# A change to a kernel

A Trainium2 kernel in Tile for eight cores. Each change is traced through the code before it is run; then its result is given, and at the end why.

## The inputs

From the reference program:

~~~python
kernel_name = 'mk_xattn_ffn_d1_seqx_r8_5b2e82'
~~~

The reference program's inputs, by name, type and shape, before any split over the cores:

~~~text
x: bfloat16 [16, 128, 128]
ctx_1024: bfloat16 [16, 128, 128]
L0_xattn_Wq: bfloat16 [128, 128]
L0_xattn_bq: bfloat16 [128]
L0_xattn_Wk: bfloat16 [128, 128]
L0_xattn_bk: bfloat16 [128]
L0_xattn_Wv: bfloat16 [128, 128]
L0_xattn_bv: bfloat16 [128]
L0_xattn_Wo: bfloat16 [128, 128]
L0_xattn_bo: bfloat16 [128]
L0_ffn_w1: bfloat16 [4, 128, 512]
L0_ffn_b1: bfloat16 [4, 512]
L0_ffn_w2: bfloat16 [4, 512, 128]
L0_ffn_b2: bfloat16 [4, 128]
L0_ffn_wr: bfloat16 [128, 4]
L0_ffn_br: bfloat16 [4]
~~~

## The kernel

This version passes the check below.

~~~python
import numpy as np
import concourse.bass as bass
import concourse.tile as tile
from concourse import mybir
BF = mybir.dt.bfloat16
F32 = mybir.dt.float32
ALU = mybir.AluOpType
ACT = mybir.ActivationFunctionType
AX = mybir.AxisListType
ET = mybir.EngineType
R8 = float(1.0 / np.sqrt(8.0))
EPS = 1e-5
CSH = 0.25
def input_shard_spec():
    sh = (("core_a", "core_b", "hbm"), None, None)
    return {"x": sh, "ctx_1024": sh}
def _bc(ap, axis, n):
    a = ap.unsqueeze(axis)
    shape = list(a.shape)
    shape[axis] = n
    return a.broadcast_to(shape)
def kernel(tc, ins, outs):
    nc = tc.nc
    out = outs[0]
    g = lambda n: ins[n]
    with (
        tc.sbuf_pool(name="sb", bufs=1) as sb,
        tc.psum_pool(name="ps", bufs=2) as ps,
    ):
        with tc.manual_schedule(engines={ET.Activation, ET.DVE, ET.PE, ET.SP, ET.Pool}):
            o_sb = body(tc, nc, g, sb, ps)
        every = [sb.tile([128, 8, 128], BF, name=f"every{b}") for b in range(2)]
        with tc.collective(replica_groups=[list(range(8))], shared_outs=[e[:] for e in every], sems=2) as cc:
            incs = [cc.remote_dma_broadcast_einops(every[b][:], o_sb[b][:], remote_sem=cc.sems[b], repeat="R p f -> S p R f") for b in range(2)]
            for b in range(2):
                cc.wait_inc(cc.sems[b], incs[b], acquire=[every[b][:]])
        for b in range(2):
            nc.sync.dma_start(out=out[:, :, :].rearrange("(r b) s d -> b s r d", b=2)[b], in_=every[b][:])
def body(tc, nc, g, sb, ps):
    V, S, PE, GP = nc.vector, nc.scalar, nc.tensor, nc.gpsimd
    def T(shape, name, dt=BF):
        return sb.tile(shape, dt, name=name)
    def P(tag, name, dt=F32):
        return ps.tile([128, 512 if dt == F32 else 1024], dt, name=name, tag=tag)
    def mm(o, l, r, start=False, stop=True):
        PE.matmul(o, l, r, start=start, stop=stop, skip_group_check=True)
    x_sb, c_sb = T([128, 2, 128], "x_sb"), T([128, 2, 128], "c_sb")
    wq, wk, wv, wo = (T([128, 128], n) for n in ("wq", "wk", "wv", "wo"))
    w1, w2 = T([128, 4, 512], "w1"), T([128, 16, 128], "w2")
    wr = T([128, 4], "wr")
    bqk = T([128, 2], "bqk")
    b1p, b2p, rowp = T([128, 512], "b1p"), T([128, 128], "b2p"), T([128, 264], "rowp")
    bvp, bop, brp = rowp[:, 0:128], rowp[:, 128:256], rowp[:, 256:260]
    D = nc.sync.dma_start
    D(out=wq[:], in_=g("L0_xattn_Wq")[:, :])
    S.dma_start(out=c_sb[:], in_=g("ctx_1024")[:, :, :].rearrange("b s d -> s b d"))
    D(out=x_sb[:], in_=g("x")[:, :, :].rearrange("b s d -> s b d"))
    S.dma_start(out=wk[:], in_=g("L0_xattn_Wk")[:, :])
    D(out=bqk[:, 1:2], in_=g("L0_xattn_bk")[:].unsqueeze(1))
    D(out=bqk[:, 0:1], in_=g("L0_xattn_bq")[:].unsqueeze(1))
    S.preload_act_table_set("natural_log_exp_and_others")
    sh = T([128, 160], "sh")
    ident = sh[:, 15:143]
    blk = T([128, 16], "blk")
    msk = T([128, 16, 16], "msk")
    kte, kto = T([128, 2, 144], "kte"), T([128, 2, 144], "kto")
    row0 = T([128, 128], "row0")
    ee = T([128, 4, 128], "ee")
    gbp = T([128, 16, 128], "gbp")
    nmk = T([128, 4, 4, 4], "nmk")
    one, on4, cen = T([128, 128], "one"), T([128, 128], "on4"), T([128, 128], "cen")
    lg = T([128, 2, 8], "lg", F32)
    mhalf, eps, ve = T([128, 1], "mhalf", F32), T([128, 1], "eps", F32), T([128, 2], "ve", F32)
    zz = T([128, 128], "zz")
    V.memset(zz[:], 0.0)
    V.memset(sh[:], 0.0)
    V.memset(blk[:], 1.0)
    V.memset(msk[:], 0.0)
    V.memset(ee[:], 0.0)
    V.memset(eps[:], EPS)
    V.memset(kte[:], 0.0)
    V.memset(kto[:], 0.0)
    V.memset(rowp[:], 0.0)
    V.memset(row0[:], 0.0)
    V.memset(row0[0:1, :], 1.0)
    V.memset(b1p[:], 0.0)
    GP.affine_select(out=sh[:], in_=sh[:], pattern=[[-1, 160]], compare_op=ALU.not_equal, fill=1.0, base=15, channel_multiplier=1)
    GP.affine_select(out=blk[:], in_=blk[:], pattern=[[-8, 16]], compare_op=ALU.is_ge, fill=0.0, base=0, channel_multiplier=1)
    GP.affine_select(out=blk[:], in_=blk[:], pattern=[[8, 16]], compare_op=ALU.is_ge, fill=0.0, base=7, channel_multiplier=-1)
    GP.affine_select(out=msk[:], in_=msk[:], pattern=[[-1, 16], [0, 16]], compare_op=ALU.is_ge, fill=-1.0e30, base=0, channel_multiplier=1)
    GP.affine_select(out=ee[:], in_=ee[:], pattern=[[-1, 4], [0, 128]], compare_op=ALU.not_equal, fill=1.0 / (128 * CSH), base=0, channel_multiplier=1)
    GP.tensor_scalar(out=cen[:], in0=ident, scalar1=-1.0 / 128, scalar2=None, op0=ALU.add)
    blkq = T([128, 16], "blkq")
    GP.tensor_scalar(out=blkq[:], in0=blk[:], scalar1=bqk[:, 0:1], scalar2=R8, op0=ALU.mult, op1=ALU.mult)
    GP.memset(mhalf[:], -0.5)
    GP.memset(on4[:], -CSH)
    GP.memset(one[:], 1.0)
    GP.memset(lg[:], -1.0e30)
    GP.memset(b2p[:], 0.0)
    GP.memset(nmk[:], 1.0)
    D(out=w1[:], in_=g("L0_ffn_w1")[:, :, :].rearrange("e d h -> d e h"))
    D(out=wv[:], in_=g("L0_xattn_Wv")[:, :])
    D(out=bvp[0:1, :], in_=g("L0_xattn_bv")[:].unsqueeze(0))
    D(out=b1p[0:4, :], in_=g("L0_ffn_b1")[:, :])
    D(out=wo[:], in_=g("L0_xattn_Wo")[:, :])
    D(out=bop[0:1, :], in_=g("L0_xattn_bo")[:].unsqueeze(0))
    D(out=w2[:], in_=g("L0_ffn_w2")[:, :, :].rearrange("e (j h) d -> h (e j) d", j=4))
    D(out=wr[:], in_=g("L0_ffn_wr")[:, :])
    D(out=brp[0:1, :], in_=g("L0_ffn_br")[:].unsqueeze(0))
    D(out=b2p[0:4, :], in_=g("L0_ffn_b2")[:, :])
    ws = T([128, 1], "ws", F32)
    wqc = T([128, 128], "wqc")
    V.tensor_reduce(out=ws[:], in_=wq[:], axis=AX.X, op=ALU.add)
    V.scalar_tensor_tensor(out=wqc[:], in0=ws[:].broadcast_to([128, 128]), scalar=-1.0 / 128, in1=wq[:], op0=ALU.mult, op1=ALU.add)
    cT, xT = T([128, 2, 128], "cT"), T([128, 2, 128], "xT")
    wkT, wvT, wqT, woT = (T([128, 128], n) for n in ("wkT", "wvT", "wqT", "woT"))
    st1 = T([128, 2, 6], "st1", F32)
    mv1 = T([128, 2, 2], "mv1", F32)
    ln1 = T([128, 2], "ln1", F32)
    std1, rst1 = T([128, 2], "std1", F32), T([128, 2], "rst1", F32)
    dmy = P("o", "dmy")
    def warm(n, t):
        for _ in range(n):
            mm(t[:, 384:512], zz[:], zz[:], start=True)
    warm(24, dmy)
    wq_p = P("tr", "wq_p", BF)
    PE.transpose(wq_p[:, 0:128], wqc[:], ident)
    S.copy(wqT[:], wq_p[:, 0:128])
    cT_p = P("tr", "cT_p", BF)
    for b in range(2):
        PE.transpose(cT_p[:, b * 128:(b + 1) * 128], c_sb[:, b, :], ident)
    V.tensor_copy(cT[:].rearrange("p b s -> p (b s)"), cT_p[:, 0:256])
    xT_p = P("o", "xT_p", BF)
    for b in range(2):
        PE.transpose(xT_p[:, b * 128:(b + 1) * 128], x_sb[:, b, :], ident)
    V.tensor_copy(xT[:].rearrange("p b s -> p (b s)"), xT_p[:, 0:256])
    wk_p = P("o", "wk_p", BF)
    PE.transpose(wk_p[:, 0:128], wk[:], ident)
    S.copy(wkT[:], wk_p[:, 0:128])
    q_p, k_p = [P("s", "q_p0"), P("s", "q_p1")], [P("h", "k_p0e"), P("h", "k_p0o"), P("o", "k_p1")]
    qT = T([128, 2, 128], "qT")
    warm(4, q_p[0])
    mm(q_p[0][:, 0:128], wqT[:], xT[:, 0, :], start=True)
    for i in range(2):
        mm(k_p[i][:, 0:128], wkT[:], cT[:, 0, :], start=True)
    mm(k_p[2][:, 0:128], wkT[:], cT[:, 1, :], start=True)
    mm(q_p[1][:, 0:128], wqT[:], xT[:, 1, :], start=True)
    for b in range(2):
        V.bn_stats(out=st1[:, b, :], in_=x_sb[:, b, :])
    for b in range(2):
        V.bn_aggr(out=mv1[:, b, :], in_=st1[:, b, :])
    V.tensor_scalar(out=kte[:, 0, 15:143], in0=k_p[0][:, 0:128], scalar1=bqk[:, 1:2], scalar2=None, op0=ALU.add)
    S.mul(qT[:, 0, :], q_p[0][:, 0:128], R8)
    S.activation(kto[:, 0, 14:142], k_p[1][:, 0:128], ACT.Identity, bias=bqk[:, 1:2])
    S.activation(ln1[:], mv1[:, :, 1], ACT.Ln, bias=eps[:])
    pr = [T([128, 16, 128], f"pr{b}") for b in range(2)]
    sc = [None, None]
    def qk_mul(b, r, u0, n):
        base = (kte, kto)[r][:, b, 2 * u0:2 * u0 + 128]
        src = bass.AP(tensor=base.tensor, offset=base.offset, ap=[base.ap[0], [2, n], [1, 128]])
        o = pr[b][:].rearrange("p (u r) s -> p r u s", r=2)[:, r, u0:u0 + n, :]
        V.tensor_tensor(out=o, in0=_bc(qT[:, b, :], 1, n), in1=src, op=ALU.mult)
    def qk_mm(b, r, u0, n):
        if sc[b] is None:
            sc[b] = P("s", f"sc{b}")
        for u in range(u0, u0 + n):
            w = 2 * u + r
            mm(sc[b][:, w * 16:w * 16 + 16], pr[b][:, w, :], blk[:], start=(w == 0), stop=False)
    dg = T([128, 2, 128], "dg")
    kb = T([128, 32], "kb")
    kbw = T([128, 2, 256], "kbw")
    v = T([128, 2, 128], "v")
    w1c = T([128, 4, 512], "w1c")
    def w1_mm(e):
        t = P("h", f"w1_p{e}")
        mm(t[:], cen[:], w1[:, e, :], start=True, stop=False)
        mm(t[:], ee[:, e, :], b1p[:])
        return t
    def w1_ev(e, t):
        S.copy(w1c[:, e, :], t[:])
    qk_mul(0, 0, 0, 8)
    qk_mul(0, 1, 0, 4)
    qk_mul(0, 1, 4, 4)
    kb_p, kbw_p = [None, None], [None, None]
    def kb_mm(b):
        kb_p[b] = P("tr", f"kb_p{b}")
        mm(kb_p[b][:, 0:16], kte[:, b, 15:143], blkq[:], start=True)
        S.copy(kb[:, b * 16:(b + 1) * 16], kb_p[b][:, 0:16])
    def kbw_seed(b):
        kbw_p[b] = P("h", f"kbw_p{b}")
        mm(kbw_p[b][:, 0:256], ident, msk[:].rearrange("p w c -> p (w c)"), start=True, stop=False)
    def kbw_mm(b):
        for w in range(16):
            mm(kbw_p[b][:, w * 16:(w + 1) * 16], sh[:, w:w + 128], kb[:, b * 16:(b + 1) * 16], stop=(w == 15))
    def kbw_ev(b):
        S.copy(kbw[:, b, :], kbw_p[b][:, 0:256])
    kb_mm(0)
    S.activation(std1[:], ln1[:], ACT.Exp, scale=0.5)
    for b in range(2):
        GP.tensor_scalar(out=dg[:, b, :], in0=ident, scalar1=std1[:, b:b + 1], scalar2=None, op0=ALU.mult)
    GP.affine_select(out=nmk[:], in_=nmk[:], pattern=[[1, 4], [0, 4], [-1, 4]], compare_op=ALU.not_equal, fill=0.0, base=0, channel_multiplier=0)
    GP.memset(gbp[:], 0.0)
    kbw_seed(0)
    kbw_seed(1)
    S.activation(kte[:, 1, 15:143], k_p[2][:, 0:128], ACT.Identity, bias=bqk[:, 1:2])
    kbw_mm(0)
    S.mul(qT[:, 1, :], q_p[1][:, 0:128], R8)
    kbw_ev(0)
    qk_mul(1, 0, 0, 8)
    qk_mm(0, 0, 0, 8)
    kb_mm(1)
    S.activation(kto[:, 1, 14:142], k_p[2][:, 0:128], ACT.Identity, bias=bqk[:, 1:2])
    qk_mm(0, 1, 0, 4)
    t0 = w1_mm(0)
    qk_mm(0, 1, 4, 4)
    mm(sc[0][:, 0:256], dg[:, 0, :], kbw[:, 0, :], stop=False)
    kbw_mm(1)
    kbw_ev(1)
    S.activation(rst1[:], ln1[:], ACT.Exp, scale=-0.5)
    wv_p = P("tr", "wv_p", BF)
    PE.transpose(wv_p[:, 0:128], wv[:], ident)
    S.copy(wvT[:].rearrange("p (d h) -> p h d", d=8), wv_p[:, 0:128].rearrange("p (h d) -> p h d", d=8))
    w1_ev(0, t0)
    nm = T([128, 2, 16], "nm")
    a = [T([128, 16, 16], f"a{b}") for b in range(2)]
    ash = [T([128, 16, 16], f"ash{b}") for b in range(2)]
    def maxes(b):
        V.tensor_reduce(out=nm[:, b, :], in_=sc[b][:, 0:256].rearrange("p (w h) -> p h w", w=16), axis=AX.X, op=ALU.max, negate=True)
        mm(sc[b][:, 0:256], ident, _bc(nm[:, b, :], 1, 16))
        S.activation(a[b][:].rearrange("p w h -> p (w h)"), sc[b][:, 0:256], ACT.Exp, scale=rst1[:, b:b + 1])
    def shifts(b):
        for h in range(2):
            ap_ = P("tr", f"ash_p{b}{h}")
            for w in range(8 * h, 8 * h + 8):
                c = (w - 8 * h) * 16
                mm(ap_[:, c:c + 16], sh[:, 30 - w:158 - w], a[b][:, w, :], start=(c == 0), stop=(c == 112))
            S.copy(ash[b][:, 8 * h:8 * h + 8, :].rearrange("p w h -> p (w h)"), ap_[:, 0:128])
    maxes(0)
    qk_mm(1, 0, 0, 8)
    qk_mul(1, 1, 0, 4)
    qk_mul(1, 1, 4, 4)
    t1 = w1_mm(1)
    v_p = P("tr", "v_p")
    for b in range(2):
        mm(v_p[:, b * 128:(b + 1) * 128], row0[:], bvp.rearrange("o (h d) -> o d h", d=8), start=True, stop=False)
        mm(v_p[:, b * 128:(b + 1) * 128], cT[:, b, :], wvT[:])
    S.copy(v[:].rearrange("p b c -> p (b c)"), v_p[:, 0:256])
    qk_mm(1, 1, 0, 4)
    shifts(0)
    qk_mm(1, 1, 4, 4)
    mm(sc[1][:, 0:256], dg[:, 1, :], kbw[:, 1, :], stop=False)
    w1_ev(1, t1)
    t2 = w1_mm(2)
    maxes(1)
    pv = [T([128, 16, 128], f"pv{b}") for b in range(2)]
    o_p = [None, None]
    def av(b, w0, n):
        if o_p[b] is None:
            o_p[b] = P("o", f"o_p{b}")
        V.tensor_tensor(
            out=pv[b][:, w0:w0 + n, :].rearrange("p w (d h) -> p w d h", h=16),
            in0=_bc(v[:, b, :].rearrange("p (d h) -> p d h", h=16), 1, n),
            in1=_bc(ash[b][:, w0:w0 + n, :], 2, 8), op=ALU.mult)
    def av_mm(b, w0, n):
        for w in range(w0, w0 + n):
            mm(o_p[b][:, 0:128], sh[:, w:w + 128], pv[b][:, w, :], start=(w == 0), stop=False)
    def sums(b):
        for w in range(16):
            mm(o_p[b][:, 128:144], ident, a[b][:, w, :], stop=(w == 15))
    rc = T([128, 2, 16], "rc", F32)
    on = T([128, 2, 128], "on")
    oT = T([128, 2, 128], "oT")
    x2_p = [None, None]
    st2, mv2, rst2 = T([128, 2, 6], "st2", F32), T([128, 2, 2], "mv2", F32), T([128, 2], "rst2", F32)
    x2 = T([128, 2, 128], "x2", F32)
    xn2, xT2 = T([128, 2, 128], "xn2"), T([128, 2, 128], "xT2")
    def norm(b):
        V.reciprocal(rc[:, b, :], o_p[b][:, 128:144])
        V.tensor_tensor(
            out=on[:, b, :].rearrange("p (h d) -> p d h", h=16),
            in0=o_p[b][:, 0:128].rearrange("p (d h) -> p d h", h=16),
            in1=_bc(rc[:, b, :], 1, 8), op=ALU.mult)
    def o_tr(b):
        t = P("tr", f"oT_p{b}", BF)
        PE.transpose(t[:, 0:128], on[:, b, :], ident)
        V.tensor_copy(oT[:, b, :], t[:, 0:128])
    def x2_seed(b):
        x2_p[b] = P("s", f"x2_p{b}")
        mm(x2_p[b][:, 0:128], ident, x_sb[:, b, :], start=True, stop=False)
        mm(x2_p[b][:, 0:128], row0[:], bop, stop=False)
    def ln2_stats(b):
        V.bn_stats(out=st2[:, b, :], in_=x2_p[b][:, 0:128])
        V.bn_aggr(out=mv2[:, b, :], in_=st2[:, b, :])
        V.tensor_scalar(out=ve[:, b:b + 1], in0=mv2[:, b, 1:2], scalar1=EPS, scalar2=None, op0=ALU.add)
        GP.tensor_tensor(out=rst2[:, b:b + 1], in0=ve[:, b:b + 1], in1=mhalf[:], op=ALU.pow)
    def ln2_norm(b):
        V.tensor_scalar(out=xn2[:, b, :], in0=x2_p[b][:, 0:128], scalar1=mv2[:, b, 0:1], scalar2=rst2[:, b:b + 1], op0=ALU.subtract, op1=ALU.mult)
    def ln2_tr(b):
        t = P("tr", f"xT2_p{b}", BF)
        PE.transpose(t[:, 0:128], xn2[:, b, :], ident)
        V.tensor_scalar(out=xT2[:, b, :], in0=t[:, 0:128], scalar1=CSH, scalar2=None, op0=ALU.add)
    gb = T([128, 4, 4], "gb")
    b1T = T([128, 4, 4], "b1T")
    rrow = T([128, 128], "rrow")
    top, hs = T([128, 2, 8], "top", F32), T([128, 2], "hs", F32)
    th, gt = T([128, 2, 4], "th", F32), T([128, 2, 4], "gt", F32)
    def router_mm(b):
        l_p = P("tr", f"l_p{b}")
        mm(l_p[:, 0:4], row0[:], brp, start=True, stop=False)
        mm(l_p[:, 0:4], on4[:], wr[:], stop=False)
        mm(l_p[:, 0:4], xT2[:, b, :], wr[:])
        return l_p
    def router(b, l_p):
        V.tensor_copy(lg[:, b, 0:4], l_p[:, 0:4])
        V.max(out=top[:, b, :], in_=lg[:, b, :])
        V.tensor_scalar(out=hs[:, b:b + 1], in0=top[:, b, 0:1], scalar1=top[:, b, 1:2], scalar2=-0.5, op0=ALU.add, op1=ALU.mult)
    def gates(b):
        S.activation(th[:, b, :], lg[:, b, 0:4], ACT.Tanh, bias=hs[:, b:b + 1])
        V.tensor_scalar(out=th[:, b, :], in0=th[:, b, :], scalar1=1.0, scalar2=0.5, op0=ALU.add, op1=ALU.mult)
        V.scalar_tensor_tensor(out=gt[:, b, :], in0=lg[:, b, 0:4], scalar=top[:, b, 1:2], in1=th[:, b, :], op0=ALU.is_ge, op1=ALU.mult)
    y_p, yv = [[], []], {}
    hT = [[T([128, 512], f"hT{b}{e}") for e in range(4)] for b in range(2)]
    acc = T([128, 2, 128], "acc", F32)
    o_sb = [T([128, 128], f"o_sb{b}") for b in range(2)]
    def hw1(b, e):
        h_p = P("h", f"h{b}{e}")
        for j in range(4):
            mm(h_p[:, j * 128:(j + 1) * 128], w1c[:, e, j * 128:(j + 1) * 128], xT2[:, b, :], start=(j == 0), stop=(j == 3))
        S.activation(hT[b][e][:], h_p[:], ACT.Gelu)
    def yw2(b, e, tag=None):
        if tag:
            y_p[b] += [(P(tag, f"y_p{b}{e}"), e)]
        t, e0 = y_p[b][-1]
        yv[b, e] = t[:, (e - e0) * 128:(e - e0 + 1) * 128]
        for j in range(4):
            mm(yv[b, e], hT[b][e][:, j * 128:(j + 1) * 128], w2[:, e * 4 + j, :], start=(e == e0 and j == 0), stop=False)
        mm(yv[b, e], ee[:, e, :], rrow[:], stop=True)
    def combine(b, e):
        V.scalar_tensor_tensor(
            out=o_sb[b][:] if e == 3 else acc[:, b, :], in0=yv[b, e], scalar=gt[:, b, e:e + 1],
            in1=x2[:, b, :] if e == 0 else acc[:, b, :], op0=ALU.mult, op1=ALU.add)
    av(0, 0, 8)
    av(0, 8, 8)
    av_mm(0, 0, 8)
    shifts(1)
    w1_ev(2, t2)
    av_mm(0, 8, 8)
    sums(0)
    x2_seed(0)
    av(1, 0, 8)
    norm(0)
    t3 = w1_mm(3)
    w1_ev(3, t3)
    av_mm(1, 0, 8)
    o_tr(0)
    wo_p = P("tr", "wo_p", BF)
    PE.transpose(wo_p[:, 0:128], wo[:], ident)
    S.copy(woT[:], wo_p[:, 0:128])
    b1T_p = P("tr", "b1T_p", BF)
    for j in range(4):
        PE.transpose(b1T_p[:, j * 128:(j + 1) * 128], b1p[:, j * 128:(j + 1) * 128], ident)
    S.copy(b1T[:], b1T_p[:, 0:512].rearrange("p (j e) -> p e j", j=4)[:, 0:4, :])
    S.preload_act_table(ACT.Gelu)
    S.activation(gb[:], b1T[:], ACT.Gelu)
    GP.tensor_tensor(out=gbp[:, :, 0:4], in0=_bc(gb[:].rearrange("p e j -> p (e j)"), 2, 4), in1=nmk[:].rearrange("p e j f -> p (e j) f"), op=ALU.mult)
    av(1, 8, 4)
    mm(x2_p[0][:, 0:128], oT[:, 0, :], woT[:])
    av_mm(1, 8, 4)
    av(1, 12, 4)
    ln2_stats(0)
    sums(1)
    x2_seed(1)
    av_mm(1, 12, 4)
    S.copy(x2[:, 0, :], x2_p[0][:, 0:128])
    norm(1)
    c_p = P("tr", "c_p")
    mm(c_p[:, 0:128], one[:], b2p[:], start=True, stop=False)
    for k in range(8):
        mm(c_p[:, 0:128], gbp[:, k, :], w2[:, k, :], stop=False)
    ln2_norm(0)
    o_tr(1)
    ln2_tr(0)
    mm(x2_p[1][:, 0:128], oT[:, 1, :], woT[:])
    hw1(0, 0)
    ln2_stats(1)
    S.copy(x2[:, 1, :], x2_p[1][:, 0:128])
    hw1(0, 1)
    l0 = router_mm(0)
    for k in range(8, 16):
        mm(c_p[:, 0:128], gbp[:, k, :], w2[:, k, :], stop=(k == 15))
    router(0, l0)
    ln2_norm(1)
    V.tensor_scalar(out=rrow[:], in0=c_p[:, 0:128], scalar1=128 * CSH, scalar2=None, op0=ALU.mult)
    hw1(0, 2)
    ln2_tr(1)
    gates(0)
    yw2(0, 0, "o")
    hw1(0, 3)
    yw2(0, 1)
    hw1(1, 0)
    yw2(0, 2, "s")
    l1 = router_mm(1)
    combine(0, 0)
    combine(0, 1)
    router(1, l1)
    hw1(1, 1)
    gates(1)
    yw2(0, 3)
    hw1(1, 2)
    combine(0, 2)
    combine(0, 3)
    yw2(1, 0, "o")
    yw2(1, 1)
    hw1(1, 3)
    yw2(1, 2, "s")
    combine(1, 0)
    combine(1, 1)
    yw2(1, 3, "tr")
    combine(1, 2)
    combine(1, 3)
    return o_sb
~~~

## The check

Each version is built for the chip and then run in the instruction-level simulator with its race detector on. The run must end, and the outputs must be finite and agree with the reference within bounds. A version can fail by a data race, a semaphore race, a deadlock, NaN or inf, wrong values, a read of memory that it has not written, or a refusal by the build. The simulator fills memory that was never written with NaN and refuses most reads of bytes that still belong to an earlier tile. Tile gives a tile its slot at its first write; tiles of one tag take their slots in the order in which the code first writes them, while other ready work may be reordered; a deadlock over slots is found when the kernel is built. The race detector takes semaphore waits and drains, with what follows from them, as order. Queue order serves between TensorE's matmuls and transposes, except in the row-tile case below; on another engine it does not order a compute instruction's write after an earlier compute instruction's read, whatever the distance. It also counts as data races, when nothing orders them, two engines on one PSUM bank and 32-partition quadrant, reads included; two matmuls from different row tiles of one tiling mode into one bank and quadrant; and two Pool instructions in which different Q7 cores both read or both write the same 16 partitions, the cores being counted from each operand's start partition. A wait on an engine's compute instruction covers its earlier compute instructions. Most reads of SBUF or PSUM bytes last written under another tensor's name are refused, padding included.

## Change 1, to the kernel above

~~~diff
--- before.py
+++ after.py
@@ -11,6 +11,15 @@
 R8 = float(1.0 / np.sqrt(8.0))
 EPS = 1e-5
 CSH = 0.25
+def _bf16_terms(x, n):
+    r = []
+    for _ in range(n):
+        b = np.float32(np.sqrt(max(x, 0.0)))
+        b = (b.view(np.uint32) & np.uint32(0xFFFF0000)).view(np.float32)
+        r.append(float(b))
+        x -= float(b) ** 2
+    return r
+EPS3 = _bf16_terms(128 * EPS, 3)
 def input_shard_spec():
     sh = (("core_a", "core_b", "hbm"), None, None)
     return {"x": sh, "ctx_1024": sh}
@@ -48,9 +57,10 @@
     wq, wk, wv, wo = (T([128, 128], n) for n in ("wq", "wk", "wv", "wo"))
     w1, w2 = T([128, 4, 512], "w1"), T([128, 16, 128], "w2")
     wr = T([128, 4], "wr")
-    bqk = T([128, 2], "bqk")
+    bqk, boc = T([128, 2], "bqk"), T([128, 1], "boc")
+    epr, bob = T([128, 4], "epr"), T([128, 128], "bob")
     b1p, b2p, rowp = T([128, 512], "b1p"), T([128, 128], "b2p"), T([128, 264], "rowp")
-    bvp, bop, brp = rowp[:, 0:128], rowp[:, 128:256], rowp[:, 256:260]
+    bvp, brp = rowp[:, 0:128], rowp[:, 128:132]
     D = nc.sync.dma_start
     D(out=wq[:], in_=g("L0_xattn_Wq")[:, :])
     S.dma_start(out=c_sb[:], in_=g("ctx_1024")[:, :, :].rearrange("b s d -> s b d"))
@@ -97,13 +107,16 @@
     GP.memset(one[:], 1.0)
     GP.memset(lg[:], -1.0e30)
     GP.memset(b2p[:], 0.0)
+    GP.memset(epr[:], 0.0)
+    for i, e in enumerate(EPS3):
+        GP.memset(epr[0:1, i:i + 1], e)
     GP.memset(nmk[:], 1.0)
     D(out=w1[:], in_=g("L0_ffn_w1")[:, :, :].rearrange("e d h -> d e h"))
     D(out=wv[:], in_=g("L0_xattn_Wv")[:, :])
     D(out=bvp[0:1, :], in_=g("L0_xattn_bv")[:].unsqueeze(0))
     D(out=b1p[0:4, :], in_=g("L0_ffn_b1")[:, :])
     D(out=wo[:], in_=g("L0_xattn_Wo")[:, :])
-    D(out=bop[0:1, :], in_=g("L0_xattn_bo")[:].unsqueeze(0))
+    D(out=boc[:], in_=g("L0_xattn_bo")[:].unsqueeze(1))
     D(out=w2[:], in_=g("L0_ffn_w2")[:, :, :].rearrange("e (j h) d -> h (e j) d", j=4))
     D(out=wr[:], in_=g("L0_ffn_wr")[:, :])
     D(out=brp[0:1, :], in_=g("L0_ffn_br")[:].unsqueeze(0))
@@ -113,7 +126,8 @@
     V.tensor_reduce(out=ws[:], in_=wq[:], axis=AX.X, op=ALU.add)
     V.scalar_tensor_tensor(out=wqc[:], in0=ws[:].broadcast_to([128, 128]), scalar=-1.0 / 128, in1=wq[:], op0=ALU.mult, op1=ALU.add)
     cT, xT = T([128, 2, 128], "cT"), T([128, 2, 128], "xT")
-    wkT, wvT, wqT, woT = (T([128, 128], n) for n in ("wkT", "wvT", "wqT", "woT"))
+    wkT, wvT, wqT = (T([128, 128], n) for n in ("wkT", "wvT", "wqT"))
+    woT = T([128, 2, 128], "woT")
     st1 = T([128, 2, 6], "st1", F32)
     mv1 = T([128, 2, 2], "mv1", F32)
     ln1 = T([128, 2], "ln1", F32)
@@ -198,6 +212,7 @@
     S.activation(std1[:], ln1[:], ACT.Exp, scale=0.5)
     for b in range(2):
         GP.tensor_scalar(out=dg[:, b, :], in0=ident, scalar1=std1[:, b:b + 1], scalar2=None, op0=ALU.mult)
+    GP.tensor_scalar(out=bob[:], in0=one[:], scalar1=boc[:], scalar2=None, op0=ALU.mult)
     GP.affine_select(out=nmk[:], in_=nmk[:], pattern=[[1, 4], [0, 4], [-1, 4]], compare_op=ALU.not_equal, fill=0.0, base=0, channel_multiplier=0)
     GP.memset(gbp[:], 0.0)
     kbw_seed(0)
@@ -209,18 +224,16 @@
     qk_mul(1, 0, 0, 8)
     qk_mm(0, 0, 0, 8)
     kb_mm(1)
+    qk_mm(0, 1, 0, 4)
+    wv_p = P("o", "wv_p", BF)
+    PE.transpose(wv_p[:, 0:128], wv[:], ident)
+    S.copy(wvT[:].rearrange("p (d h) -> p h d", d=8), wv_p[:, 0:128].rearrange("p (h d) -> p h d", d=8))
     S.activation(kto[:, 1, 14:142], k_p[2][:, 0:128], ACT.Identity, bias=bqk[:, 1:2])
-    qk_mm(0, 1, 0, 4)
-    t0 = w1_mm(0)
     qk_mm(0, 1, 4, 4)
     mm(sc[0][:, 0:256], dg[:, 0, :], kbw[:, 0, :], stop=False)
     kbw_mm(1)
+    S.activation(rst1[:], ln1[:], ACT.Exp, scale=-0.5)
     kbw_ev(1)
-    S.activation(rst1[:], ln1[:], ACT.Exp, scale=-0.5)
-    wv_p = P("tr", "wv_p", BF)
-    PE.transpose(wv_p[:, 0:128], wv[:], ident)
-    S.copy(wvT[:].rearrange("p (d h) -> p h d", d=8), wv_p[:, 0:128].rearrange("p (h d) -> p h d", d=8))
-    w1_ev(0, t0)
     nm = T([128, 2, 16], "nm")
     a = [T([128, 16, 16], f"a{b}") for b in range(2)]
     ash = [T([128, 16, 16], f"ash{b}") for b in range(2)]
@@ -237,21 +250,23 @@
             S.copy(ash[b][:, 8 * h:8 * h + 8, :].rearrange("p w h -> p (w h)"), ap_[:, 0:128])
     maxes(0)
     qk_mm(1, 0, 0, 8)
-    qk_mul(1, 1, 0, 4)
-    qk_mul(1, 1, 4, 4)
-    t1 = w1_mm(1)
-    v_p = P("tr", "v_p")
+    qk_mul(1, 1, 0, 8)
+    v_p = P("o", "v_p")
     for b in range(2):
         mm(v_p[:, b * 128:(b + 1) * 128], row0[:], bvp.rearrange("o (h d) -> o d h", d=8), start=True, stop=False)
         mm(v_p[:, b * 128:(b + 1) * 128], cT[:, b, :], wvT[:])
+    t0 = w1_mm(0)
+    qk_mm(1, 1, 0, 8)
+    mm(sc[1][:, 0:256], dg[:, 1, :], kbw[:, 1, :], stop=False)
+    V.tensor_copy(w1c[:, 0, :], t0[:])
+    shifts(0)
     S.copy(v[:].rearrange("p b c -> p (b c)"), v_p[:, 0:256])
-    qk_mm(1, 1, 0, 4)
-    shifts(0)
-    qk_mm(1, 1, 4, 4)
-    mm(sc[1][:, 0:256], dg[:, 1, :], kbw[:, 1, :], stop=False)
+    t1 = w1_mm(1)
+    maxes(1)
     w1_ev(1, t1)
-    t2 = w1_mm(2)
-    maxes(1)
+    wo_p = P("h", "wo_p")
+    mm(wo_p[:, 0:128], wo[:], ident, start=True)
+    mm(wo_p[:, 128:256], wo[:], cen[:])
     pv = [T([128, 16, 128], f"pv{b}") for b in range(2)]
     o_p = [None, None]
     def av(b, w0, n):
@@ -271,7 +286,7 @@
     on = T([128, 2, 128], "on")
     oT = T([128, 2, 128], "oT")
     x2_p = [None, None]
-    st2, mv2, rst2 = T([128, 2, 6], "st2", F32), T([128, 2, 2], "mv2", F32), T([128, 2], "rst2", F32)
+    sq, rst2 = T([128, 131], "sq"), T([128, 2], "rst2", F32)
     x2 = T([128, 2, 128], "x2", F32)
     xn2, xT2 = T([128, 2, 128], "xn2"), T([128, 2, 128], "xT2")
     def norm(b):
@@ -285,16 +300,20 @@
         PE.transpose(t[:, 0:128], on[:, b, :], ident)
         V.tensor_copy(oT[:, b, :], t[:, 0:128])
     def x2_seed(b):
-        x2_p[b] = P("s", f"x2_p{b}")
-        mm(x2_p[b][:, 0:128], ident, x_sb[:, b, :], start=True, stop=False)
-        mm(x2_p[b][:, 0:128], row0[:], bop, stop=False)
+        t = x2_p[b] = P("s", f"x2_p{b}")
+        mm(t[:, 0:128], ident, x_sb[:, b, :], start=True, stop=False)
+        mm(t[:, 128:256], xT[:, b, :], cen[:], stop=False)
+        mm(t[:, 0:128], bob[:], ident, stop=False)
+        mm(t[:, 128:256], bob[:], cen[:], stop=False)
+        mm(t[:, 256:259], row0[:], epr[:, 0:3], stop=False)
+    def x2_mm(b):
+        mm(x2_p[b][:, 0:256], oT[:, b, :], woT[:].rearrange("p c d -> p (c d)"))
     def ln2_stats(b):
-        V.bn_stats(out=st2[:, b, :], in_=x2_p[b][:, 0:128])
-        V.bn_aggr(out=mv2[:, b, :], in_=st2[:, b, :])
-        V.tensor_scalar(out=ve[:, b:b + 1], in0=mv2[:, b, 1:2], scalar1=EPS, scalar2=None, op0=ALU.add)
+        S.activation(sq[:], x2_p[b][:, 128:259], ACT.Square, scale=float(1.0 / np.sqrt(128.0)), accum_out=ve[:, b:b + 1])
         GP.tensor_tensor(out=rst2[:, b:b + 1], in0=ve[:, b:b + 1], in1=mhalf[:], op=ALU.pow)
+        S.copy(x2[:, b, :], x2_p[b][:, 0:128])
     def ln2_norm(b):
-        V.tensor_scalar(out=xn2[:, b, :], in0=x2_p[b][:, 0:128], scalar1=mv2[:, b, 0:1], scalar2=rst2[:, b:b + 1], op0=ALU.subtract, op1=ALU.mult)
+        V.tensor_scalar(out=xn2[:, b, :], in0=x2_p[b][:, 128:256], scalar1=rst2[:, b:b + 1], scalar2=None, op0=ALU.mult)
     def ln2_tr(b):
         t = P("tr", f"xT2_p{b}", BF)
         PE.transpose(t[:, 0:128], xn2[:, b, :], ident)
@@ -318,7 +337,7 @@
         S.activation(th[:, b, :], lg[:, b, 0:4], ACT.Tanh, bias=hs[:, b:b + 1])
         V.tensor_scalar(out=th[:, b, :], in0=th[:, b, :], scalar1=1.0, scalar2=0.5, op0=ALU.add, op1=ALU.mult)
         V.scalar_tensor_tensor(out=gt[:, b, :], in0=lg[:, b, 0:4], scalar=top[:, b, 1:2], in1=th[:, b, :], op0=ALU.is_ge, op1=ALU.mult)
-    y_p, yv = [[], []], {}
+    yv = {}
     hT = [[T([128, 512], f"hT{b}{e}") for e in range(4)] for b in range(2)]
     acc = T([128, 2, 128], "acc", F32)
     o_sb = [T([128, 128], f"o_sb{b}") for b in range(2)]
@@ -327,14 +346,14 @@
         for j in range(4):
             mm(h_p[:, j * 128:(j + 1) * 128], w1c[:, e, j * 128:(j + 1) * 128], xT2[:, b, :], start=(j == 0), stop=(j == 3))
         S.activation(hT[b][e][:], h_p[:], ACT.Gelu)
-    def yw2(b, e, tag=None):
-        if tag:
-            y_p[b] += [(P(tag, f"y_p{b}{e}"), e)]
-        t, e0 = y_p[b][-1]
-        yv[b, e] = t[:, (e - e0) * 128:(e - e0 + 1) * 128]
+    def yseed(b, es, tag):
+        t = P(tag, f"y_p{b}{es[0]}")
+        for k, e in enumerate(es):
+            yv[b, e] = t[:, k * 128:(k + 1) * 128]
+            mm(yv[b, e], ee[:, e, :], rrow[:], start=(k == 0), stop=False)
+    def yw2(b, e):
         for j in range(4):
-            mm(yv[b, e], hT[b][e][:, j * 128:(j + 1) * 128], w2[:, e * 4 + j, :], start=(e == e0 and j == 0), stop=False)
-        mm(yv[b, e], ee[:, e, :], rrow[:], stop=True)
+            mm(yv[b, e], hT[b][e][:, j * 128:(j + 1) * 128], w2[:, e * 4 + j, :], stop=(j == 3))
     def combine(b, e):
         V.scalar_tensor_tensor(
             out=o_sb[b][:] if e == 3 else acc[:, b, :], in0=yv[b, e], scalar=gt[:, b, e:e + 1],
@@ -342,63 +361,59 @@
     av(0, 0, 8)
     av(0, 8, 8)
     av_mm(0, 0, 8)
+    sums(0)
     shifts(1)
+    av_mm(0, 8, 8)
+    t2 = w1_mm(2)
+    S.copy(woT[:].rearrange("p c d -> p (c d)"), wo_p[:, 0:256])
+    S.preload_act_table(ACT.Gelu)
     w1_ev(2, t2)
-    av_mm(0, 8, 8)
-    sums(0)
     x2_seed(0)
     av(1, 0, 8)
     norm(0)
-    t3 = w1_mm(3)
-    w1_ev(3, t3)
+    av(1, 8, 8)
     av_mm(1, 0, 8)
     o_tr(0)
-    wo_p = P("tr", "wo_p", BF)
-    PE.transpose(wo_p[:, 0:128], wo[:], ident)
-    S.copy(woT[:], wo_p[:, 0:128])
+    sums(1)
     b1T_p = P("tr", "b1T_p", BF)
     for j in range(4):
         PE.transpose(b1T_p[:, j * 128:(j + 1) * 128], b1p[:, j * 128:(j + 1) * 128], ident)
-    S.copy(b1T[:], b1T_p[:, 0:512].rearrange("p (j e) -> p e j", j=4)[:, 0:4, :])
-    S.preload_act_table(ACT.Gelu)
-    S.activation(gb[:], b1T[:], ACT.Gelu)
+    S.activation(gb[:], b1T_p[:, 0:512].rearrange("p (j e) -> p e j", j=4)[:, 0:4, :], ACT.Gelu)
     GP.tensor_tensor(out=gbp[:, :, 0:4], in0=_bc(gb[:].rearrange("p e j -> p (e j)"), 2, 4), in1=nmk[:].rearrange("p e j f -> p (e j) f"), op=ALU.mult)
-    av(1, 8, 4)
-    mm(x2_p[0][:, 0:128], oT[:, 0, :], woT[:])
-    av_mm(1, 8, 4)
-    av(1, 12, 4)
+    x2_mm(0)
+    av_mm(1, 8, 8)
     ln2_stats(0)
-    sums(1)
+    t3 = w1_mm(3)
+    w1_ev(3, t3)
     x2_seed(1)
-    av_mm(1, 12, 4)
-    S.copy(x2[:, 0, :], x2_p[0][:, 0:128])
+    c_p = P("o", "c_p")
+    mm(c_p[:, 0:128], one[:], b2p[:], start=True, stop=False)
+    for k in range(6):
+        mm(c_p[:, 0:128], gbp[:, k, :], w2[:, k, :], stop=False)
     norm(1)
-    c_p = P("tr", "c_p")
-    mm(c_p[:, 0:128], one[:], b2p[:], start=True, stop=False)
-    for k in range(8):
-        mm(c_p[:, 0:128], gbp[:, k, :], w2[:, k, :], stop=False)
     ln2_norm(0)
     o_tr(1)
     ln2_tr(0)
-    mm(x2_p[1][:, 0:128], oT[:, 1, :], woT[:])
+    x2_mm(1)
+    ln2_stats(1)
     hw1(0, 0)
-    ln2_stats(1)
-    S.copy(x2[:, 1, :], x2_p[1][:, 0:128])
     hw1(0, 1)
     l0 = router_mm(0)
-    for k in range(8, 16):
+    for k in range(6, 16):
         mm(c_p[:, 0:128], gbp[:, k, :], w2[:, k, :], stop=(k == 15))
+    V.tensor_scalar(out=rrow[:], in0=c_p[:, 0:128], scalar1=128 * CSH, scalar2=None, op0=ALU.mult)
     router(0, l0)
     ln2_norm(1)
-    V.tensor_scalar(out=rrow[:], in0=c_p[:, 0:128], scalar1=128 * CSH, scalar2=None, op0=ALU.mult)
     hw1(0, 2)
     ln2_tr(1)
     gates(0)
-    yw2(0, 0, "o")
+    yseed(0, (0, 1), "o")
+    yw2(0, 0)
     hw1(0, 3)
     yw2(0, 1)
     hw1(1, 0)
-    yw2(0, 2, "s")
+    yseed(0, (2, 3), "s")
+    yw2(0, 2)
     l1 = router_mm(1)
     combine(0, 0)
     combine(0, 1)
@@ -409,13 +424,16 @@
     hw1(1, 2)
     combine(0, 2)
     combine(0, 3)
-    yw2(1, 0, "o")
+    yseed(1, (0, 1), "o")
+    yw2(1, 0)
     yw2(1, 1)
     hw1(1, 3)
-    yw2(1, 2, "s")
+    yseed(1, (2,), "s")
+    yseed(1, (3,), "tr")
+    yw2(1, 2)
     combine(1, 0)
     combine(1, 1)
-    yw2(1, 3, "tr")
+    yw2(1, 3)
     combine(1, 2)
     combine(1, 3)
     return o_sb
~~~

### Trace

1. Hunks in order.
 - `_bf16_terms`/`EPS3`: three host constants.
 - New tiles `boc` [128,1], `epr` [128,4], `bob` [128,128]; `bop` goes, and `brp` moves to `rowp[:, 128:132]`.
 - Pool memsets of `epr`; the `bo` DMA now lands in `boc`.
 - `woT` becomes [128,2,128].
 - `bob` is built on Pool.
 - `wv_p` moves to tag "o" and earlier; `t0` moves later; `rst1` goes ahead of `kbw_ev(1)`.
 - `qk_mul(1,1)`/`qk_mm(1,1)` merge to n=8; `v_p` moves to tag "o"; `w1c[:,0]` is evacuated by Vector; `wo_p` is a matmul pair in tag "h".
 - `st2`, `mv2` are replaced by `sq`; `x2_seed`, `x2_mm`, `ln2_stats`, `ln2_norm` are rewritten.
 - `yseed` is split from `yw2`; the tail is reordered; `c_p` goes to tag "o"; `gb` is read straight from PSUM.

2. Constants. 128·1e-5 = 1.28e-3, whose root is about 0.0358, truncated to bf16. The residue stays positive because truncation rounds down, and `max(x, 0.0)` guards it. All three terms are exact in bf16, so the memsets store them without loss. `epr` is zeroed, then `epr[0:1, i:i+1]` is written. Both start at partition 0, so the same Q7 core owns that partition in both; different cores never write one group of 16.

3. `rowp`. The memset covers all 264 columns before the DMAs. `bvp` is 0:128 and `brp` is 128:132, which are disjoint. `bop` has no remaining reader: `x2_seed` now uses `bob`.

4. `bob`: `in0=one[:]`, `scalar1=boc[:]`. `one` is memset on Pool earlier, and `boc` comes from its DMA, issued before. All operands are in SBUF. Per-partition scalars in bf16 convert on load on the Vector engine; for Pool, the running `blkq` line uses a bf16 `bqk[:, 0:1]` in the same form. Result: bob[d,s] = bo[d].

5. Tag "o", two slots, in write order: dmy, xT_p, wk_p, k_p1, wv_p, v_p, o_p0, o_p1, c_p, y_p00, y_p10. Does any first write wait for a reader coded later?
 - wv_p needs wk_p, read by `S.copy(wkT...)` long before.
 - v_p needs wv_p, whose last reader is the `wvT` copy, still ahead of the v_p matmuls.
 - o_p0 needs k_p1 (the `kto[:, 1, 14:142]` activation); o_p1 needs v_p (the `v` copy, before `maxes(1)`).
 - c_p needs o_p0: `norm(0)` stands earlier. y_p00 needs o_p1: `norm(1)`. y_p10 needs c_p: the `rrow` line.
 Every release points backwards.

6. Tag "h": k_p0e, k_p0o, kbw_p0, kbw_p1, w1_p0, w1_p1, wo_p, w1_p2, w1_p3, h00, and on. w1_p0 needs `kbw_ev(0)`; w1_p1 needs `kbw_ev(1)`; wo_p needs `V.tensor_copy(w1c[:, 0, :], t0[:])`, coded before it; w1_p2 needs `w1_ev(1, t1)`; w1_p3 needs `S.copy(woT...)`, coded before `w1_mm(3)`; h00 needs `w1_ev(2)`; h01 needs `w1_ev(3)`. No cycle.

7. Tag "s": q_p0, q_p1, sc0, sc1, x2_p0, x2_p1, y_p02, y_p12. x2_p0 needs sc0, last read by the Exp of `maxes(0)`; y_p02 needs `ln2_norm(0)` and the x2 copy; y_p12 needs `ln2_norm(1)`. Tag "tr": wq_p, cT_p, kb_p0, kb_p1, four ash tiles, oT_p0, b1T_p, oT_p1, xT2_p0, l_p0, xT2_p1, l_p1, y_p13. l_p1 needs l_p0, read by `router(0, l0)` earlier; y_p13 needs xT2_p1. The slots therefore make no cycle either.

8. `wo_p`: `mm(wo_p[:, 0:128], wo[:], ident, start=True)` gives wo.T. The second gives wo.T centred over its output column. It has no start; are stale bits there? The Trainium skill's PSUM page states that a first matmul clears the bits of the whole 2 KiB bank over its quadrants, so columns 128:256 are overwritten. The copy takes 256 columns into `woT`, 2×128. Shapes agree.

9. `x2_seed`. First write starts at 0:128, clearing the bank. xT.T @ cen = x minus its row mean, into 128:256 with clear bits; then `bob.T @ ident` adds bo[d], and `bob.T @ cen` adds bo centred. `row0.T @ epr[:, 0:3]` puts the three terms in 256:259. `x2_mm` adds 256 columns at 0:256 and leaves 256:259 alone. So 0:128 is x2, 128:256 is x2 − mean, and columns up to 259 are all written: no NaN in `x2_p[b][:, 128:259]`.

10. `ln2_stats`: Square with scale 1/√128 over 131 columns sums to var + 1.28e-3/128 = var + EPS. That matches the removed `bn_aggr` plus EPS. `sq` is [128,131], as wide as the source; `ve` is fp32, so the sum is not low precision. Does `accum_out` need a prior value in `ve`? The ScalarE activation-tables page says that results along the free dim are added in the engine's own accumulator; nothing printed seeds it from `ve`. The Pool pow then reads `ve`, written just before. `ln2_norm` multiplies the centred columns by `rst2`, equal to the old subtract and multiply. Square may sit outside the Gelu set; the skill's ScalarE page says a load is placed before an activation needing one, so that costs time only.

11. `sums(0)` now precedes `av_mm(0, 8, 8)`. The start was at w=0 of `av_mm(0, 0, 8)`; columns 128:144 begin with clear bits and then accumulate. Later av matmuls carry start=False and touch 0:128 only. The last has stop=False, then `norm` reads; `last_mm` has no effect, and `maxes` already reads `sc` after a stop=False matmul. For b=1 the start again precedes `sums(1)`, and `av_mm(1, 8, 8)` precedes `norm(1)`.

12. `qk_mul(1, 1, 0, 8)`: last source end 2·7+128 = 142, inside 144. The `kto[:, 1]` activation comes before. Two matmul runs w = 1,3..15 follow `qk_mm(1,0)`, which started at w=0. `dg` for b=1 reads `kbw[:,1]`, evacuated before.

13. `yseed`: k=0 starts, k=1 finds clear bits. No second start in that bank, so e=1's seed survives until `yw2(0,1)`. `rrow` is written before the first `yseed`. y_p12 and y_p13 are single-entry. `combine(1,2)` follows both `yw2(1,2)` and `yw2(1,3)`.

14. `c_p`: k 0..5, then 6..15, with only other banks started between: each k once. `gbp` is written by Pool before. `gb` reads bf16 from PSUM on ScalarE, [128,4,4] with steps 1 and 128; reads may be any dtype. `b1T` is left without a writer, but also without a reader.

15. Banks: ScalarE's x2 copy and Vector's `ln2_norm` share x2_p's bank; Tile serialises a same-bank pair of two engines within a tensor, reads included. `sq` is rewritten for b=1 on one engine, tracked by Tile as an overlapping write.

16. Weighing: slots, seeds and algebra close. What remains is rounding of the separately rounded centred Wo in bf16, of the same size as existing weight rounding, with a slight chance of a changed top-2 choice. The riskiest new access is the 131-column Square with `accum_out`, closed by `mm(t[:, 256:259], row0[:], epr[:, 0:3], stop=False)` filling the last columns. The forecast is a pass.

Verdict before the run: it passes the check (chance of passing: 85 in 100).

### Result

The version passed the check.

## Why change 1 passed

A near version read memory that it had not written, or went out of bounds:

~~~text
concourse.bass_interp.WorkerFailure: Worker process crashed during simulation: 1 (exit code 1), 2 (exit code 1), 3 (exit code 1), 4 (exit code 1), 5 (exit code 1), 6 (exit code 1), 7 (exit code 1), 8 (exit code 1)
Worker 1 raised RuntimeError: Attempt to read data for sbuf tensor boc_112 (id: 16) accessed memory that's uninitialized
(The other workers' errors are in this exception's `raised`, and on stderr.)
~~~

From that version to this one:

~~~diff
--- before.py
+++ after.py
@@ -111,5 +111,4 @@
     for i, e in enumerate(EPS3):
         GP.memset(epr[0:1, i:i + 1], e)
-    GP.tensor_scalar(out=bob[:], in0=one[:], scalar1=boc[:], scalar2=None, op0=ALU.mult)
     GP.memset(nmk[:], 1.0)
     D(out=w1[:], in_=g("L0_ffn_w1")[:, :, :].rearrange("e d h -> d e h"))
@@ -214,4 +213,5 @@
     for b in range(2):
         GP.tensor_scalar(out=dg[:, b, :], in0=ident, scalar1=std1[:, b:b + 1], scalar2=None, op0=ALU.mult)
+    GP.tensor_scalar(out=bob[:], in0=one[:], scalar1=boc[:], scalar2=None, op0=ALU.mult)
     GP.affine_select(out=nmk[:], in_=nmk[:], pattern=[[1, 4], [0, 4], [-1, 4]], compare_op=ALU.not_equal, fill=0.0, base=0, channel_multiplier=0)
     GP.memset(gbp[:], 0.0)
~~~

The place that could most easily break is the new operand `boc`. The column is written only by `D(out=boc[:], in_=g("L0_xattn_bo")[:].unsqueeze(1))`. The near version had the Pool line `GP.tensor_scalar(out=bob[:], in0=one[:], scalar1=boc[:], ...)` right after the `epr` memsets and before that DMA in code order. Dependencies follow the order in which the code traces accesses, so the read had no earlier write to wait for. The message names exactly this tensor: "Attempt to read data for sbuf tensor boc_112 ... accessed memory that's uninitialized".

The two versions differ only by moving that line. In the passing one it stands after the `dg` loop, below the DMA, so the read of `boc` becomes a read after write and gets a wait on the DMA. `one` is memset before both positions. `bob` is first read in `x2_seed(0)`, below either position.

The rule comes from the code's order together with the message: the bytes of a tile that a Pool instruction like this `GP.tensor_scalar` reads must be written, in code order, before that read. The squared columns are written in time too: `x2_seed` fills columns 0 to 258 of its bank before `x2_p[b][:, 128:259]` is squared.

The trace in hindsight. The forecast was right. Step 4 decides it, naming `one` and `boc` as written before the Pool read: "`boc` comes from its DMA, issued before", which is the order the near version lacked. Step 10's accumulator was argued from a page and from printed lines; the pass agrees with it in the simulator. Step 12 is false in "Two matmul runs": `qk_mm(1, 1, 0, 8)` is one run of 8 matmuls; the values of w that the step names are right. Step 14 stands in "with only other banks started between: each k once": no start falls in `c_p`'s bank between its two runs. The pass settles the doubts over slots, the seeds and the rounding of the centred `woT` for this check; the chip was not run.

To carry over. When a change adds a tile filled by a DMA and an instruction that reads it, check that the DMA line stands above the read in code order, since Tile can only wait for a write that it has already traced.
